# A change to a kernel

A Trainium2 kernel in raw Bass. Each change is traced through the code before it is run; then its result is given, and at the end why.

## The inputs

From the reference program:

~~~python
kernel_name = 'mk_adj_preln_d1_adj_r2_bb32ed'
_drawn_inputs = setup_inputs
def setup_inputs(seed: int=0):
    np.random.seed(seed)
    _w = jnp.asarray
    def _rec_inputs():
        import jax
        import jax.numpy as jnp
        _gk = jax.random.key(seed)
        x = -8.776e-05 + 1 * jax.random.normal(jax.random.fold_in(_gk, 1), (10000, 128), jnp.float32)
        _a = jax.random.bernoulli(jax.random.fold_in(_gk, 2), 0.0016, (10000, 10000))
        _a = jnp.logical_or(_a, jnp.eye(10000, dtype=bool))
        _af = _a.astype(jnp.float32)
        _af = _af * jax.random.uniform(jax.random.fold_in(_gk, 3), (10000, 10000), jnp.float32, 0.05, 1)
        adj = _af
        return (x, adj)
    x, adj = _rec_inputs()
    def _L0_gnn_setup():
        import jax, jax.numpy as jnp
        import numpy as np
        N_USER = 10000
        N_ITEM = 10000
        HID = 128
        key = jax.random.key(seed)
        k1, k2, k3, k4, k5, k6, k7 = jax.random.split(key, 7)
        scale = 1.0 / np.sqrt(HID)
        return {'user_feat': jax.random.normal(k1, (N_USER, HID), dtype=jnp.float32), 'item_feat': jax.random.normal(k2, (N_ITEM, HID), dtype=jnp.float32), 'adj': jax.random.uniform(k3, (N_USER, N_ITEM), dtype=jnp.float32), 'W_item': jax.random.uniform(k4, (HID, HID), dtype=jnp.float32, minval=-scale, maxval=scale), 'b_item': jax.random.uniform(k5, (HID,), dtype=jnp.float32, minval=-scale, maxval=scale), 'W_user': jax.random.uniform(k6, (HID, HID), dtype=jnp.float32, minval=-scale, maxval=scale), 'b_user': jax.random.uniform(k7, (HID,), dtype=jnp.float32, minval=-scale, maxval=scale)}
    _L0_gnn_all = _L0_gnn_setup()
    _L0_gnn_in = {k: v for k, v in _L0_gnn_all.items() if k in ('item_feat', 'W_item', 'b_item', 'W_user', 'b_user')}
    del _L0_gnn_all
    return {'x': x, 'adj': adj, 'L0_gnn_item_feat': _L0_gnn_in['item_feat'], 'L0_gnn_W_item': _L0_gnn_in['W_item'], 'L0_gnn_b_item': _L0_gnn_in['b_item'], 'L0_gnn_W_user': _L0_gnn_in['W_user'], 'L0_gnn_b_user': _L0_gnn_in['b_user']}
def setup_inputs(seed=0):
    import zlib
    import numpy as np
    out = dict(_drawn_inputs(seed))
    spreads = {}
    factors = {}
    for name, (base, spread) in spreads.items():
        noise = np.random.default_rng([zlib.crc32(name.encode()), seed]).standard_normal(out[name].shape)
        drawn = base * np.exp(spread * noise) if base else spread * noise
        out[name] = jnp.asarray(drawn.astype(out[name].dtype))
    for name, factor in factors.items():
        out[name] = (out[name] * factor).astype(out[name].dtype)
    return out
~~~

## The kernel

This version passes the check below.

~~~python
from contextlib import ExitStack
import concourse.bass as bass
from concourse import mybir
P = 128
N_USER = 10000
N_ITEM = 10000
HID = 128
EPS = 1e-5
ACC_BANKS = 4
BANK_PITCH = 512
SLOT_W = ACC_BANKS * BANK_PITCH
BANK_W = 512
GROUP_W = ACC_BANKS * BANK_W
GROUPS = -(-N_USER // GROUP_W)
LAST_BANK_W = N_USER - (GROUPS * ACC_BANKS - 1) * BANK_W
BLOCK = 32
SLICES = HID // BLOCK
UNIT_BLOCKS = BANK_W // BLOCK
GROUP_BLOCKS = GROUP_W // BLOCK
WARM_BLOCKS = P // BLOCK
RING_GAP = 96
CHUNKS = N_ITEM // P
REM = N_ITEM - CHUNKS * P
A_SLOTS = 6
S_SLOTS = 3
LOADS = CHUNKS // A_SLOTS
SPLITS = CHUNKS // S_SLOTS
ROWS_BLOCK = 32
REM_AFTER = 2
TRIO = 3
TRIOS = CHUNKS // TRIO
TRIO_W = TRIO * P
H_BANKS = 2
LEAD = 2
ITEM_SLOTS = 2
PIECE_TRIOS = A_SLOTS // TRIO
PIECES = TRIOS // PIECE_TRIOS
PIECE_W = PIECE_TRIOS * TRIO_W
UNITS = ACC_BANKS
BODY = 12
H_REM_AT = 3 * BODY
REM_AT = H_REM_AT + 4
FREE = 1
SPLIT_TILES = 9
ROWS_AT = 5
PARTS = ACC_BANKS - 1
WARM_FIRST = 5
WARM_THEN = 8
assert 0 < LAST_BANK_W <= BANK_W <= BANK_PITCH and BANK_W % BLOCK == 0 and SLICES * BLOCK == P
assert CHUNKS % S_SLOTS == 0 and CHUNKS % A_SLOTS == 0 and CHUNKS % TRIO == 0 and A_SLOTS % TRIO == 0
assert PIECES * PIECE_TRIOS == TRIOS and PIECES == LOADS
assert REM < ROWS_BLOCK and ACC_BANKS * ROWS_BLOCK <= P
F32 = mybir.dt.float32
F32R = mybir.dt.float32r
ALU = mybir.AluOpType
ACT = mybir.ActivationFunctionType
AX_X = mybir.AxisListType.X
SUM_AT = 14
SUM_EVERY = 2
MEAN_AT = 23
CENTRE_AT = 26
SQUARE_AT = 29
SUM_SQUARES_AT = 30
EVERY = 5
VAR_AT = 48
EPS_AT = 51
SQRT_AT = 54
ROOT_AT = 55
NORM_AT = 57
USER_AT = 59
X_AT = 14
AHEAD = 2
def unit_at(c, at, every):
    k, rest = divmod(c - at, every)
    return k if rest == 0 and 0 <= k < UNITS else None
def bank_w(g, k):
    return LAST_BANK_W if g == GROUPS - 1 and k == ACC_BANKS - 1 else BANK_W
def blocks(g, k):
    return slice(k * UNIT_BLOCKS, k * UNIT_BLOCKS + -(-bank_w(g, k) // BLOCK))
def group_w(g):
    return sum(bank_w(g, k) for k in range(ACC_BANKS))
def graph_layer(nc, adj_tiles, adj_rem, ones_row, item_t, x_slices, x_t, mean_of, w_item_t, b_item_rows, w_user_t, b_user, out_t):
    with ExitStack() as ctx:
        def sb(name, shape, dt=F32):
            return ctx.enter_context(nc.sbuf_tensor(name, shape, dt))
        def sem(name):
            return ctx.enter_context(nc.semaphore(name))
        wi = sb("wi", [P, HID])
        wu = sb("wu", [P, HID])
        bi = sb("bi", [P, HID])
        sb("gap", [P, RING_GAP])
        hi_ring = sb("hi_ring", [P, S_SLOTS, SLOT_W], F32R)
        lo_ring = sb("lo_ring", [P, S_SLOTS, SLOT_W], F32R)
        h_hi = sb("h_hi", [P, CHUNKS, HID], F32R)
        h_lo = sb("h_lo", [P, CHUNKS, HID], F32R)
        a_ring = sb("a_ring", [P, A_SLOTS, SLOT_W])
        a_rem = sb("a_rem", [P, BANK_W])
        h_rem = sb("h_rem", [P, HID])
        items = sb("items", [P, ITEM_SLOTS, PIECE_W])
        items_rem = sb("items_rem", [P, REM])
        h_full = sb("h_full", [P, H_BANKS, TRIO, HID])
        h_full_rem = sb("h_full_rem", [REM, HID])
        spread = sb("spread", [P, P])
        y = sb("y", [P, ACC_BANKS, BANK_W])
        rows = sb("rows", [P, GROUP_BLOCKS, BLOCK])
        normed_t = sb("normed_t", [P, UNIT_BLOCKS, BLOCK])
        squares = normed_t
        stat = sb("stat", [P, 5, GROUP_BLOCKS])
        sums, var, std, inv, root = (stat[:, i, :] for i in range(5))
        banks = [[ctx.enter_context(nc.psum_tensor(f"acc{half}{k}", [P, 512], F32)) for k in range(ACC_BANKS)] for half in range(2)]
        h_banks, h_rem_bank, warm_bank = banks[1][2:4], banks[1][1], banks[1][0]
        def acc_of(g):
            return banks[g % 2]
        def means_of(g):
            return banks[(g + 1) % 2][0][:, 0:GROUP_BLOCKS]
        def variances_of(g):
            return banks[(g + 1) % 2][0][:, GROUP_BLOCKS:2 * GROUP_BLOCKS]
        bias_loaded = sem("bias_loaded")
        w_item_loaded = sem("w_item_loaded")
        user_loaded = sem("user_loaded")
        item_loaded = [sem(f"item_loaded{i}") for i in range(ITEM_SLOTS)]
        item_first_loaded = sem("item_first_loaded")
        item_rem_loaded = sem("item_rem_loaded")
        a_loaded = [sem(f"a_loaded{s}") for s in range(A_SLOTS)]
        part_hi = sem("part_hi")
        part_lo = sem("part_lo")
        rem_loaded = sem("rem_loaded")
        ones_loaded = sem("ones_loaded")
        rows_loaded = [sem(f"rows_loaded{k}") for k in range(UNITS)]
        warm_set = sem("warm_set")
        spread_loaded = sem("spread_loaded")
        h_done = sem("h_done")
        h_summed = sem("h_summed")
        h_hi_set = sem("h_hi_set")
        h_lo_set = sem("h_lo_set")
        h_rem_done = sem("h_rem_done")
        h_rem_summed = sem("h_rem_summed")
        rem_set = sem("rem_set")
        hi_written = sem("hi_written")
        lo_written = [sem(f"lo_written{s}") for s in range(A_SLOTS)]
        chunk_used = [sem(f"chunk_used{s}") for s in range(S_SLOTS)]
        acc_done = sem("acc_done")
        y_ready = [sem(f"y_ready{k}") for k in range(ACC_BANKS)]
        stored = sem("stored")
        last_stored = sem("last_stored")
        rem_used = sem("rem_used")
        chain = sem("chain")
        summed = sem("summed")
        mean_ready = sem("mean_ready")
        centred_ready = sem("centred_ready")
        squares_ready = sem("squares_ready")
        squares_summed = sem("squares_summed")
        variance_done = sem("variance_done")
        var_ready = sem("var_ready")
        std_ready = sem("std_ready")
        root_ready = sem("root_ready")
        normed_ready = sem("normed_ready")
        normed_t_ready = sem("normed_t_ready")
        user_done = sem("user_done")
        x_loaded = sem("x_loaded")
        block = ctx.enter_context(nc.Block())
        @block.sync
        def _(sp):
            def load_piece(piece):
                slot = piece % ITEM_SLOTS
                if piece >= ITEM_SLOTS:
                    sp.wait_ge(h_done, PIECE_TRIOS * (piece - ITEM_SLOTS + 1))
                sp.dma_start(items[:, slot, :], item_t[:, piece * PIECE_W:(piece + 1) * PIECE_W]).then_inc(item_loaded[slot], 16)
            def load_tile(g, c):
                s, turn = c % A_SLOTS, g * LOADS + c // A_SLOTS
                if turn > 0:
                    sp.wait_ge(lo_written[s], turn)
                sp.dma_start(a_ring[:, s, 0:group_w(g)], adj_tiles[g * CHUNKS + c, :, 0:group_w(g)]).then_inc(a_loaded[s], 16)
            def load_rem(g):
                if g > 0:
                    sp.wait_ge(rem_used, g)
                for k in range(ACC_BANKS):
                    row = k * ROWS_BLOCK
                    sp.dma_start(a_rem[row:row + REM, 0:bank_w(g, k)], adj_rem[g * ACC_BANKS + k, :, 0:bank_w(g, k)]).then_inc(rem_loaded, 16)
            def store(k):
                sp.wait_ge(y_ready[k], GROUPS)
                sp.dma_start(out_t[GROUPS - 1, :, k, 0:bank_w(GROUPS - 1, k)], y[:, k, 0:bank_w(GROUPS - 1, k)]).then_inc(last_stored, 16)
            sp.dma_start(items[:, 0, 0:TRIO_W], item_t[:, 0:TRIO_W]).then_inc(item_first_loaded, 16)
            load_tile(0, 0)
            sp.dma_start(items[:, 0, TRIO_W:PIECE_W], item_t[:, TRIO_W:PIECE_W]).then_inc(item_loaded[0], 16)
            load_tile(0, 1)
            load_tile(0, 2)
            load_piece(1)
            for c in range(3, A_SLOTS):
                load_tile(0, c)
            sp.dma_start(items_rem[:, :], item_t[:, CHUNKS * P:N_ITEM]).then_inc(item_rem_loaded, 16)
            sp.dma_start(wu[:, :], w_user_t).then_inc(user_loaded, 16)
            sp.dma_start(spread[:, :], mean_of).then_inc(spread_loaded, 16)
            for k in range(ACC_BANKS):
                row = k * ROWS_BLOCK + REM
                sp.dma_start(h_rem[row:row + 1, :], b_user).then_inc(user_loaded, 16)
                sp.dma_start(a_rem[row:row + 1, :], ones_row).then_inc(ones_loaded, 16)
            for g in range(GROUPS):
                for turn in range(LOADS):
                    if turn == REM_AFTER:
                        load_rem(g)
                    if g == 0 and 1 <= turn < PIECES - 1:
                        load_piece(turn + 1)
                    for s in range(A_SLOTS):
                        if g > 0 or turn > 0:
                            load_tile(g, turn * A_SLOTS + s)
            for k in range(ACC_BANKS):
                store(k)
            sp.wait_ge(last_stored, 16 * ACC_BANKS)
        @block.gpsimd
        def _(pool):
            nc.gpsimd.memset(normed_t[:, 0:WARM_BLOCKS, :], 1.0).then_inc(warm_set, 1)
            def load_rows(g, k):
                pool.dma_start(rows[:, blocks(g, k), :], x_slices[g, :, blocks(g, k), :]).then_inc(rows_loaded[k], 16)
            def load_x(g, k):
                pool.dma_start(y[:, k, 0:bank_w(g, k)], x_t[g, :, k, 0:bank_w(g, k)]).then_inc(x_loaded, 16)
            for g in range(GROUPS):
                if g > 0:
                    for k in range(ACC_BANKS):
                        pool.wait_ge(y_ready[k], g)
                        pool.dma_start(out_t[g - 1, :, k, :], y[:, k, :]).then_inc(stored, 16)
                    pool.wait_ge(stored, g * (16 * ACC_BANKS))
                if g == 0:
                    for k in range(UNITS):
                        pool.wait_ge(hi_written, ROWS_AT + EVERY * k)
                        load_rows(0, k)
                for k in range(UNITS):
                    pool.wait_ge(hi_written, g * CHUNKS + X_AT + k * BODY)
                    load_x(g, k)
                if g + 1 < GROUPS:
                    for k in range(UNITS):
                        pool.wait_ge(normed_t_ready, g * UNITS + k + 1)
                        load_rows(g + 1, k)
        @block.scalar
        def _(act):
            act.dma_start(wi[:, :], w_item_t).then_inc(w_item_loaded, 16)
            act.dma_start(bi[:, :], b_item_rows).then_inc(bias_loaded, 16)
            def tile_there(g, c):
                act.wait_ge(a_loaded[c % A_SLOTS], (g * LOADS + c // A_SLOTS + 1) * 16)
            def slot_free(g, c):
                uses = g * SPLITS + c // S_SLOTS
                if uses > 0:
                    act.wait_ge(chunk_used[c % S_SLOTS], uses)
            def round_hi(g, c):
                s, r = c % A_SLOTS, c % S_SLOTS
                tile_there(g, c)
                slot_free(g, c)
                nc.scalar.copy(hi_ring[:, r, 0:group_w(g)], a_ring[:, s, 0:group_w(g)]).then_inc(hi_written, 1)
            def round_part(c, k):
                s, r = c % A_SLOTS, c % S_SLOTS
                if k == 0:
                    tile_there(0, c)
                    slot_free(0, c)
                cols = slice(k * BANK_W, (k + 1) * BANK_W)
                nc.scalar.copy(hi_ring[:, r, cols], a_ring[:, s, cols]).then_inc(part_hi if k < PARTS else hi_written, 1)
            def h_round_hi(trio):
                act.wait_ge(h_summed, trio + 1)
                nc.scalar.copy(h_hi[:, trio * TRIO:(trio + 1) * TRIO, :], h_full[:, trio % H_BANKS, :, :]).then_inc(h_hi_set, 1)
            def h_rem_round():
                act.wait_ge(h_rem_summed, 1)
                for k in range(ACC_BANKS):
                    row = k * ROWS_BLOCK
                    nc.scalar.copy(h_rem[row:row + REM, :], h_full_rem[:, :]).then_inc(rem_set, 1)
            def square(g, k):
                u, b = g * UNITS + k, blocks(g, k)
                n = b.stop - b.start
                act.wait_ge(centred_ready, u + 1)
                if k > 0:
                    act.wait_ge(squares_summed, u)
                elif g > 0:
                    act.wait_ge(user_done, u)
                nc.scalar.activation(squares[:, 0:n, :], rows[:, b, :], ACT.Square).then_inc(squares_ready, 1)
            def root_of_var(g):
                act.wait_ge(var_ready, g + 1)
                nc.scalar.activation(std, var, ACT.Sqrt).then_inc(std_ready, 1)
            for g in range(GROUPS):
                for c in range(CHUNKS):
                    if g == 0 and c < SPLIT_TILES:
                        for part in range(ACC_BANKS):
                            if c == 0 and part == 0:
                                h_round_hi(0)
                            round_part(c, part)
                    else:
                        round_hi(g, c)
                    if g == 0 and c in (1, 4):
                        h_round_hi(1 if c == 1 else 2)
                    if g == 0 and c % TRIO == 0 and c >= 2 * TRIO and c // TRIO + 1 < TRIOS:
                        h_round_hi(c // TRIO + 1)
                    if g == 0 and c == REM_AT:
                        h_rem_round()
                    k = unit_at(c, SQUARE_AT, EVERY)
                    if k is not None:
                        square(g, k)
                    if c == SQRT_AT:
                        root_of_var(g)
        @block.vector
        def _(dve):
            def subtract_lo(g, c):
                s, r = c % A_SLOTS, c % S_SLOTS
                dve.wait_ge(hi_written, g * CHUNKS + c + 1)
                n = group_w(g)
                nc.vector.tensor_tensor(lo_ring[:, r, 0:n], a_ring[:, s, 0:n], hi_ring[:, r, 0:n], ALU.subtract).then_inc(lo_written[s], 1)
            def subtract_part(c, k):
                s, r = c % A_SLOTS, c % S_SLOTS
                if k < PARTS:
                    dve.wait_ge(part_hi, c * PARTS + k + 1)
                else:
                    dve.wait_ge(hi_written, c + 1)
                cols = slice(k * BANK_W, (k + 1) * BANK_W)
                nc.vector.tensor_tensor(lo_ring[:, r, cols], a_ring[:, s, cols], hi_ring[:, r, cols],
                                        ALU.subtract).then_inc(part_lo if k < PARTS else lo_written[s], 1)
            def h_add_bias(trio):
                dve.wait_ge(h_done, trio + 1)
                nc.vector.tensor_tensor(h_full[:, trio % H_BANKS, :, :],
                                        h_banks[trio % H_BANKS][:, 0:TRIO_W].rearrange("p (c d) -> p c d", d=HID),
                                        bi[:, :].unsqueeze(1).broadcast_to([P, TRIO, HID]), ALU.add).then_inc(h_summed, 1)
            def h_subtract_lo(trio):
                dve.wait_ge(h_hi_set, trio + 1)
                nc.vector.tensor_tensor(h_lo[:, trio * TRIO:(trio + 1) * TRIO, :], h_full[:, trio % H_BANKS, :, :],
                                        h_hi[:, trio * TRIO:(trio + 1) * TRIO, :], ALU.subtract).then_inc(h_lo_set, 1)
            def h_rem_add_bias():
                dve.wait_ge(h_rem_done, 1)
                nc.vector.tensor_tensor(h_full_rem[:, :], h_rem_bank[0:REM, 0:HID], bi[0:REM, :], ALU.add).then_inc(h_rem_summed, 1)
            def sum_rows(g, k):
                b = blocks(g, k)
                dve.wait_ge(rows_loaded[k], 16 * (g + 1))
                nc.vector.reduce_sum(sums[:, b], rows[:, b, :], AX_X).then_inc(summed, 1)
            def wide(b):
                return [P, b.stop - b.start, BLOCK]
            def centre(g, k):
                b = blocks(g, k)
                dve.wait_ge(mean_ready, g + 1)
                nc.vector.tensor_tensor(rows[:, b, :], rows[:, b, :], means_of(g)[:, b].unsqueeze(2).broadcast_to(wide(b)),
                                        ALU.subtract).then_inc(centred_ready, 1)
            def sum_squares(g, k):
                u, b = g * UNITS + k, blocks(g, k)
                n = b.stop - b.start
                dve.wait_ge(squares_ready, u + 1)
                nc.vector.reduce_sum(sums[:, b], squares[:, 0:n, :], AX_X).then_inc(squares_summed, 1)
            def add_eps(g):
                n = blocks(g, UNITS - 1).stop
                dve.wait_ge(variance_done, g + 1)
                nc.vector.tensor_scalar(var[:, 0:n], variances_of(g)[:, 0:n], EPS, None, ALU.add).then_inc(var_ready, 1)
            steps = 4
            def root_step(g):
                dve.wait_ge(std_ready, g + 1)
                nc.vector.reciprocal(inv, std).then_inc(chain, 1)
                dve.wait_ge(chain, g * steps + 1)
                nc.vector.tensor_tensor(root, inv, var, ALU.mult).then_inc(chain, 1)
                dve.wait_ge(chain, g * steps + 2)
                nc.vector.tensor_tensor(inv, root, std, ALU.add).then_inc(chain, 1)
                dve.wait_ge(chain, g * steps + 3)
                nc.vector.tensor_scalar(root, inv, 0.5, None, ALU.mult).then_inc(chain, 1)
                dve.wait_ge(chain, g * steps + 4)
                nc.vector.reciprocal(inv, root).then_inc(root_ready, 1)
            def norm(g, k):
                u, b = g * UNITS + k, blocks(g, k)
                n = b.stop - b.start
                dve.wait_ge(root_ready, g + 1)
                nc.vector.scalar_tensor_tensor(out=rows[:, b, :], in0=rows[:, b, :], scalar=0.0,
                                               in1=inv[:, b].unsqueeze(2).broadcast_to(wide(b)), op0=ALU.max,
                                               op1=ALU.mult).then_inc(normed_ready, 1)
                dve.wait_ge(normed_ready, u + 1)
                if k > 0:
                    dve.wait_ge(user_done, u)
                nc.vector.transpose(normed_t[:, 0:n, :], rows[:, b, :]).then_inc(normed_t_ready, 1)
            def empty(g, k):
                cols = y[:, k, 0:bank_w(g, k)]
                dve.wait_ge(x_loaded, 16 * ACC_BANKS * (g + 1))
                if k < PARTS:
                    dve.wait_ge(acc_done, g * PARTS + k + 1)
                else:
                    dve.wait_ge(chunk_used[(CHUNKS - 1) % S_SLOTS], (g + 1) * SPLITS)
                nc.vector.scalar_tensor_tensor(out=cols, in0=acc_of(g)[k][:, 0:bank_w(g, k)], scalar=0.0, in1=cols,
                                               op0=ALU.max, op1=ALU.add).then_inc(y_ready[k], 1)
            dve.wait_ge(bias_loaded, 16)
            h_add_bias(0)
            for g in range(GROUPS):
                for c in range(CHUNKS):
                    if g == 0 and c < SPLIT_TILES:
                        for part in range(ACC_BANKS):
                            if c == 0 and part == 0:
                                h_subtract_lo(0)
                            subtract_part(c, part)
                            if c == 1 and part == 1:
                                h_add_bias(1)
                    else:
                        subtract_lo(g, c)
                    if g == 0:
                        if c == 2:
                            h_subtract_lo(1)
                        if c == 3:
                            h_add_bias(2)
                        if c == 4:
                            h_subtract_lo(2)
                            h_add_bias(3)
                        if c % TRIO == 0 and c >= 2 * TRIO and c // TRIO + 1 < TRIOS:
                            h_subtract_lo(c // TRIO + 1)
                        if c % TRIO == 1 and c >= 2 * TRIO and c // TRIO + LEAD < TRIOS:
                            h_add_bias(c // TRIO + LEAD)
                        if c == H_REM_AT + 1:
                            h_rem_add_bias()
                    elif c == AHEAD - 1:
                        empty(g - 1, 0)
                        empty(g - 1, 1)
                    elif c == AHEAD:
                        empty(g - 1, 2)
                        empty(g - 1, 3)
                    if c == EPS_AT:
                        add_eps(g)
                    if c == ROOT_AT:
                        root_step(g)
                    for at, every, step in ((SUM_AT, SUM_EVERY, sum_rows), (CENTRE_AT, EVERY, centre),
                                            (SUM_SQUARES_AT, EVERY, sum_squares), (NORM_AT, EVERY, norm)):
                        k = unit_at(c, at, every)
                        if k is not None:
                            step(g, k)
            for k in range(ACC_BANKS):
                empty(GROUPS - 1, k)
        @block.tensor
        def _(pe):
            def warm(times):
                for _ in range(times):
                    warm_in = normed_t[:, 0:WARM_BLOCKS, :].rearrange("p b i -> p (b i)")
                    nc.tensor.matmul(warm_bank[:, 0:P], warm_in, warm_in, start=True, stop=True, skip_group_check=True)
            def h_trio(trio):
                piece, part = divmod(trio, PIECE_TRIOS)
                slot, bank = piece % ITEM_SLOTS, h_banks[trio % H_BANKS]
                if trio == 0:
                    pe.wait_ge(item_first_loaded, 16)
                else:
                    pe.wait_ge(item_loaded[slot], 16 * (piece // ITEM_SLOTS + 1))
                if trio >= H_BANKS:
                    pe.wait_ge(h_summed, trio - H_BANKS + 1)
                for m in range(TRIO):
                    at = part * TRIO_W + m * P
                    last = nc.tensor.matmul(bank[:, m * HID:(m + 1) * HID], items[:, slot, at:at + P], wi[:, :],
                                            start=(m == 0), stop=True, skip_group_check=True)
                last.then_inc(h_done, 1)
            def h_rem_product():
                pe.wait_ge(item_rem_loaded, 16)
                nc.tensor.matmul(h_rem_bank[0:REM, 0:HID], items_rem[:, :], wi[:, :],
                                 start=True, stop=True, skip_group_check=True).then_inc(h_rem_done, 1)
            def mean_product(g):
                n = blocks(g, UNITS - 1).stop
                if g > 0:
                    pe.wait_ge(y_ready[0], g)
                if g == 0:
                    pe.wait_ge(spread_loaded, 16)
                pe.wait_ge(summed, UNITS * (g + 1))
                nc.tensor.matmul(means_of(g)[:, 0:n], spread[:, :], sums[:, 0:n], start=True, stop=True,
                                 skip_group_check=True).then_inc(mean_ready, 1)
            def variance_product(g):
                n = blocks(g, UNITS - 1).stop
                pe.wait_ge(squares_summed, UNITS * (g + 1))
                nc.tensor.matmul(variances_of(g)[:, 0:n], spread[:, :], sums[:, 0:n], start=True, stop=True,
                                 skip_group_check=True).then_inc(variance_done, 1)
            def user_product(g, k):
                if (g, k) == (0, 0):
                    pe.wait_ge(user_loaded, 16 + 16 * ACC_BANKS)
                pe.wait_ge(normed_t_ready, g * UNITS + k + 1)
                columns = normed_t[:, :, :].rearrange("p b i -> p (b i)")[:, 0:bank_w(g, k)]
                nc.tensor.matmul(acc_of(g)[k][:, 0:bank_w(g, k)], wu[:, :], columns, start=False, stop=False,
                                 skip_group_check=True).then_inc(user_done, 1)
            def left_over(g):
                if g == 0:
                    pe.wait_ge(rem_set, ACC_BANKS)
                    pe.wait_ge(ones_loaded, 16 * ACC_BANKS)
                pe.wait_ge(rem_loaded, (g + 1) * (16 * ACC_BANKS))
                for k in range(ACC_BANKS):
                    rows_k = slice(k * ROWS_BLOCK, k * ROWS_BLOCK + REM + 1)
                    last = nc.tensor.matmul(acc_of(g)[k][:, 0:bank_w(g, k)], h_rem[rows_k, :], a_rem[rows_k, 0:bank_w(g, k)],
                                            start=False, stop=False, skip_group_check=True)
                last.then_inc(rem_used, 1)
            def tile(g, c):
                s, r, acc = c % A_SLOTS, c % S_SLOTS, acc_of(g)
                split = g == 0 and c < SPLIT_TILES
                for k in range(ACC_BANKS):
                    if split and k < PARTS:
                        pe.wait_ge(part_hi, c * PARTS + k + 1)
                    elif split or k == 0:
                        pe.wait_ge(hi_written, g * CHUNKS + c + 1)
                    if c == 0 and g > 1:
                        pe.wait_ge(y_ready[k], g - 1)
                    cols = slice(k * BANK_W, k * BANK_W + bank_w(g, k))
                    hi, lo = hi_ring[:, r, cols], lo_ring[:, r, cols]
                    nc.tensor.matmul(acc[k][:, 0:bank_w(g, k)], h_lo[:, c, :], hi, start=(c == 0), stop=False, skip_group_check=True)
                    nc.tensor.matmul(acc[k][:, 0:bank_w(g, k)], h_hi[:, c, :], hi, start=False, stop=False, skip_group_check=True)
                    if split and k < PARTS:
                        pe.wait_ge(part_lo, c * PARTS + k + 1)
                    elif split or k == 0:
                        pe.wait_ge(lo_written[s], g * LOADS + c // A_SLOTS + 1)
                    last = nc.tensor.matmul(acc[k][:, 0:bank_w(g, k)], h_hi[:, c, :], lo, start=False, stop=(c == CHUNKS - 1),
                                            skip_group_check=True)
                    if k == PARTS:
                        last.then_inc(chunk_used[r], 1)
                    elif c == CHUNKS - 1:
                        last.then_inc(acc_done, 1)
            pe.wait_ge(warm_set, 1)
            warm(WARM_FIRST)
            pe.wait_ge(w_item_loaded, 16)
            h_trio(0)
            warm(WARM_THEN)
            for g in range(GROUPS):
                if g > 0:
                    pe.wait_ge(normed_t_ready, g * UNITS)
                if g == 1:
                    pe.wait_ge(h_summed, TRIOS)
                    pe.wait_ge(h_rem_summed, 1)
                for c in range(CHUNKS):
                    if g == 0:
                        if c == 1:
                            h_trio(1)
                        if c in (TRIO, TRIO + 1):
                            h_trio(c - 1)
                        if c % TRIO == 0 and c >= 2 * TRIO and c // TRIO + LEAD < TRIOS:
                            h_trio(c // TRIO + LEAD)
                        if c == H_REM_AT:
                            h_rem_product()
                    if c == MEAN_AT:
                        mean_product(g)
                    if c == VAR_AT:
                        variance_product(g)
                    k = unit_at(c, USER_AT, EVERY)
                    if k is not None:
                        user_product(g, k)
                    if c == REM_AT:
                        left_over(g)
                    if g == 0 and c % TRIO == 0:
                        pe.wait_ge(h_lo_set, c // TRIO + 1)
                    tile(g, c)
def kernel(x, adj, L0_gnn_item_feat, L0_gnn_W_item, L0_gnn_b_item, L0_gnn_W_user, L0_gnn_b_user):
    import numpy as np
    import concourse.bacc as bacc
    from concourse.bass_utils import run_bass_kernel_spmd
    x, adj = np.asarray(x), np.asarray(adj)
    full = CHUNKS * P
    tiles = np.zeros((GROUPS * GROUP_W, CHUNKS, P), np.float32)
    tiles[:N_USER] = adj[:, :full].reshape(N_USER, CHUNKS, P)
    left = np.zeros((GROUPS * GROUP_W, REM), np.float32)
    left[:N_USER] = adj[:, full:]
    x_padded = np.zeros((GROUPS * GROUP_W, HID), np.float32)
    x_padded[:N_USER] = x
    arrays = {
        "adj_tiles": tiles.reshape(GROUPS, GROUP_W, CHUNKS, P).transpose(0, 2, 3, 1).reshape(GROUPS * CHUNKS, P, GROUP_W),
        "adj_rem": left.reshape(GROUPS * ACC_BANKS, BANK_W, REM).transpose(0, 2, 1),
        "ones_row": np.ones((1, BANK_W), np.float32),
        "item_t": np.asarray(L0_gnn_item_feat).T,
        "x_slices": x_padded.reshape(GROUPS, GROUP_BLOCKS, BLOCK, SLICES, BLOCK).transpose(0, 3, 2, 1, 4).reshape(GROUPS, P, GROUP_BLOCKS, BLOCK),
        "x_t": x_padded.reshape(GROUPS, ACC_BANKS, BANK_W, HID).transpose(0, 3, 1, 2),
        "mean_of": np.tile(np.eye(BLOCK, dtype=np.float32) / HID, (SLICES, SLICES)),
        "w_item_t": np.asarray(L0_gnn_W_item).T,
        "b_item_rows": np.tile(np.asarray(L0_gnn_b_item).reshape(1, HID), (P, 1)),
        "w_user_t": np.asarray(L0_gnn_W_user).T,
        "b_user": np.asarray(L0_gnn_b_user).reshape(1, HID),
    }
    nc = bacc.Bacc("TRN2", target_bir_lowering=False, num_devices=1)
    given, args = {}, []
    for name, a in arrays.items():
        a = np.ascontiguousarray(a)
        given[f"in_{name}"] = a
        args.append(nc.dram_tensor(f"in_{name}", a.shape, mybir.dt.from_np(a.dtype), kind="ExternalInput").ap())
    out_t = nc.dram_tensor("out_t", (GROUPS, HID, ACC_BANKS, BANK_W), F32, kind="ExternalOutput").ap()
    graph_layer(nc, *args, out_t)
    r = run_bass_kernel_spmd(nc, [given], core_ids=[0])
    return np.ascontiguousarray(r.results[0]["out_t"].transpose(0, 2, 3, 1).reshape(GROUPS * GROUP_W, HID)[:N_USER])
~~~

## The check

Each version is built for the chip and then run in the instruction-level simulator with its race detector on. The run must end, and the outputs must be finite and agree with the reference within bounds. A version can fail by a data race, a semaphore race, a deadlock, NaN or inf, wrong values, a read of memory that it has not written, or a refusal by the build. The simulator fills memory that was never written with NaN and refuses most reads of bytes that still belong to an earlier tile.

## Change 1, to the kernel above

~~~diff
--- before.py
+++ after.py
@@ -41,11 +41,12 @@
 H_REM_AT = 3 * BODY
 REM_AT = H_REM_AT + 4
 FREE = 1
-SPLIT_TILES = 9
+QUARTERED = 2
+HALVED = 12
 ROWS_AT = 5
 PARTS = ACC_BANKS - 1
 WARM_FIRST = 5
-WARM_THEN = 8
+WARM_THEN = 4
 assert 0 < LAST_BANK_W <= BANK_W <= BANK_PITCH and BANK_W % BLOCK == 0 and SLICES * BLOCK == P
 assert CHUNKS % S_SLOTS == 0 and CHUNKS % A_SLOTS == 0 and CHUNKS % TRIO == 0 and A_SLOTS % TRIO == 0
 assert PIECES * PIECE_TRIOS == TRIOS and PIECES == LOADS
@@ -77,17 +78,23 @@
     return LAST_BANK_W if g == GROUPS - 1 and k == ACC_BANKS - 1 else BANK_W
 def blocks(g, k):
     return slice(k * UNIT_BLOCKS, k * UNIT_BLOCKS + -(-bank_w(g, k) // BLOCK))
+def parts_of(g, c):
+    if g > 0 or c >= QUARTERED + HALVED:
+        return 1
+    return ACC_BANKS if c < QUARTERED else ACC_BANKS // 2
+def parts_before(c):
+    return sum(parts_of(0, i) - 1 for i in range(c))
 def group_w(g):
     return sum(bank_w(g, k) for k in range(ACC_BANKS))
-def graph_layer(nc, adj_tiles, adj_rem, ones_row, item_t, x_slices, x_t, mean_of, w_item_t, b_item_rows, w_user_t, b_user, out_t):
+def graph_layer(nc, adj_tiles, adj_rem, ones_row, item_t, x_slices, x_t, mean_of, w_item_and_bias, w_user_t, b_user, out_t):
     with ExitStack() as ctx:
         def sb(name, shape, dt=F32):
             return ctx.enter_context(nc.sbuf_tensor(name, shape, dt))
         def sem(name):
             return ctx.enter_context(nc.semaphore(name))
-        wi = sb("wi", [P, HID])
+        wi_bi = sb("wi_bi", [P, 2, HID])
+        wi, bi = wi_bi[:, 0, :], wi_bi[:, 1, :]
         wu = sb("wu", [P, HID])
-        bi = sb("bi", [P, HID])
         sb("gap", [P, RING_GAP])
         hi_ring = sb("hi_ring", [P, S_SLOTS, SLOT_W], F32R)
         lo_ring = sb("lo_ring", [P, S_SLOTS, SLOT_W], F32R)
@@ -115,7 +122,6 @@
             return banks[(g + 1) % 2][0][:, 0:GROUP_BLOCKS]
         def variances_of(g):
             return banks[(g + 1) % 2][0][:, GROUP_BLOCKS:2 * GROUP_BLOCKS]
-        bias_loaded = sem("bias_loaded")
         w_item_loaded = sem("w_item_loaded")
         user_loaded = sem("user_loaded")
         item_loaded = [sem(f"item_loaded{i}") for i in range(ITEM_SLOTS)]
@@ -129,6 +135,11 @@
         rows_loaded = [sem(f"rows_loaded{k}") for k in range(UNITS)]
         warm_set = sem("warm_set")
         spread_loaded = sem("spread_loaded")
+        h_first_done = sem("h_first_done")
+        h_first_summed = sem("h_first_summed")
+        h_first_hi_set = sem("h_first_hi_set")
+        h_first_lo_set = sem("h_first_lo_set")
+        a_half_loaded = sem("a_half_loaded")
         h_done = sem("h_done")
         h_summed = sem("h_summed")
         h_hi_set = sem("h_hi_set")
@@ -181,7 +192,9 @@
                 sp.wait_ge(y_ready[k], GROUPS)
                 sp.dma_start(out_t[GROUPS - 1, :, k, 0:bank_w(GROUPS - 1, k)], y[:, k, 0:bank_w(GROUPS - 1, k)]).then_inc(last_stored, 16)
             sp.dma_start(items[:, 0, 0:TRIO_W], item_t[:, 0:TRIO_W]).then_inc(item_first_loaded, 16)
-            load_tile(0, 0)
+            for half, landed in ((0, a_half_loaded), (1, a_loaded[0])):
+                cols = slice(half * GROUP_W // 2, (half + 1) * GROUP_W // 2)
+                sp.dma_start(a_ring[:, 0, cols], adj_tiles[0, :, cols]).then_inc(landed, 16)
             sp.dma_start(items[:, 0, TRIO_W:PIECE_W], item_t[:, TRIO_W:PIECE_W]).then_inc(item_loaded[0], 16)
             load_tile(0, 1)
             load_tile(0, 2)
@@ -233,8 +246,7 @@
                         load_rows(g + 1, k)
         @block.scalar
         def _(act):
-            act.dma_start(wi[:, :], w_item_t).then_inc(w_item_loaded, 16)
-            act.dma_start(bi[:, :], b_item_rows).then_inc(bias_loaded, 16)
+            act.dma_start(wi_bi[:, :, :], w_item_and_bias).then_inc(w_item_loaded, 16)
             def tile_there(g, c):
                 act.wait_ge(a_loaded[c % A_SLOTS], (g * LOADS + c // A_SLOTS + 1) * 16)
             def slot_free(g, c):
@@ -246,14 +258,23 @@
                 tile_there(g, c)
                 slot_free(g, c)
                 nc.scalar.copy(hi_ring[:, r, 0:group_w(g)], a_ring[:, s, 0:group_w(g)]).then_inc(hi_written, 1)
-            def round_part(c, k):
-                s, r = c % A_SLOTS, c % S_SLOTS
-                if k == 0:
+            def round_part(c, part, parts):
+                s, r, w = c % A_SLOTS, c % S_SLOTS, GROUP_W // parts
+                if c == 0 and part < parts // 2:
+                    act.wait_ge(a_half_loaded, 16)
+                elif c == 0 or part == 0:
                     tile_there(0, c)
                     slot_free(0, c)
-                cols = slice(k * BANK_W, (k + 1) * BANK_W)
-                nc.scalar.copy(hi_ring[:, r, cols], a_ring[:, s, cols]).then_inc(part_hi if k < PARTS else hi_written, 1)
+                cols = slice(part * w, (part + 1) * w)
+                nc.scalar.copy(hi_ring[:, r, cols], a_ring[:, s, cols]).then_inc(part_hi if part < parts - 1 else hi_written, 1)
+            def h_first_round_hi():
+                act.wait_ge(h_first_summed, 1)
+                nc.scalar.copy(h_hi[:, 0, :], h_full[:, 0, 0, :]).then_inc(h_first_hi_set, 1)
             def h_round_hi(trio):
+                if trio == 0:
+                    act.wait_ge(h_summed, 1)
+                    nc.scalar.copy(h_hi[:, 1:TRIO, :], h_full[:, 0, 1:TRIO, :]).then_inc(h_hi_set, 1)
+                    return
                 act.wait_ge(h_summed, trio + 1)
                 nc.scalar.copy(h_hi[:, trio * TRIO:(trio + 1) * TRIO, :], h_full[:, trio % H_BANKS, :, :]).then_inc(h_hi_set, 1)
             def h_rem_round():
@@ -275,11 +296,14 @@
                 nc.scalar.activation(std, var, ACT.Sqrt).then_inc(std_ready, 1)
             for g in range(GROUPS):
                 for c in range(CHUNKS):
-                    if g == 0 and c < SPLIT_TILES:
-                        for part in range(ACC_BANKS):
+                    parts = parts_of(g, c)
+                    if parts > 1:
+                        for part in range(parts):
                             if c == 0 and part == 0:
+                                h_first_round_hi()
+                            if c == 0 and part == 2:
                                 h_round_hi(0)
-                            round_part(c, part)
+                            round_part(c, part, parts)
                     else:
                         round_hi(g, c)
                     if g == 0 and c in (1, 4):
@@ -300,22 +324,36 @@
                 dve.wait_ge(hi_written, g * CHUNKS + c + 1)
                 n = group_w(g)
                 nc.vector.tensor_tensor(lo_ring[:, r, 0:n], a_ring[:, s, 0:n], hi_ring[:, r, 0:n], ALU.subtract).then_inc(lo_written[s], 1)
-            def subtract_part(c, k):
-                s, r = c % A_SLOTS, c % S_SLOTS
-                if k < PARTS:
-                    dve.wait_ge(part_hi, c * PARTS + k + 1)
+            def subtract_part(c, part, parts):
+                s, r, w = c % A_SLOTS, c % S_SLOTS, GROUP_W // parts
+                if part < parts - 1:
+                    dve.wait_ge(part_hi, parts_before(c) + part + 1)
                 else:
                     dve.wait_ge(hi_written, c + 1)
-                cols = slice(k * BANK_W, (k + 1) * BANK_W)
+                cols = slice(part * w, (part + 1) * w)
                 nc.vector.tensor_tensor(lo_ring[:, r, cols], a_ring[:, s, cols], hi_ring[:, r, cols],
-                                        ALU.subtract).then_inc(part_lo if k < PARTS else lo_written[s], 1)
+                                        ALU.subtract).then_inc(part_lo if part < parts - 1 else lo_written[s], 1)
+            def h_first_add_bias():
+                dve.wait_ge(h_first_done, 1)
+                nc.vector.tensor_tensor(h_full[:, 0, 0, :], h_rem_bank[:, 0:HID], bi, ALU.add).then_inc(h_first_summed, 1)
+            def h_first_subtract_lo():
+                dve.wait_ge(h_first_hi_set, 1)
+                nc.vector.tensor_tensor(h_lo[:, 0, :], h_full[:, 0, 0, :], h_hi[:, 0, :], ALU.subtract).then_inc(h_first_lo_set, 1)
             def h_add_bias(trio):
                 dve.wait_ge(h_done, trio + 1)
+                if trio == 0:
+                    nc.vector.tensor_tensor(h_full[:, 0, 1:TRIO, :], h_banks[0][:, HID:TRIO_W].rearrange("p (c d) -> p c d", d=HID),
+                                            bi.unsqueeze(1).broadcast_to([P, TRIO - 1, HID]), ALU.add).then_inc(h_summed, 1)
+                    return
                 nc.vector.tensor_tensor(h_full[:, trio % H_BANKS, :, :],
                                         h_banks[trio % H_BANKS][:, 0:TRIO_W].rearrange("p (c d) -> p c d", d=HID),
-                                        bi[:, :].unsqueeze(1).broadcast_to([P, TRIO, HID]), ALU.add).then_inc(h_summed, 1)
+                                        bi.unsqueeze(1).broadcast_to([P, TRIO, HID]), ALU.add).then_inc(h_summed, 1)
             def h_subtract_lo(trio):
                 dve.wait_ge(h_hi_set, trio + 1)
+                if trio == 0:
+                    nc.vector.tensor_tensor(h_lo[:, 1:TRIO, :], h_full[:, 0, 1:TRIO, :], h_hi[:, 1:TRIO, :],
+                                            ALU.subtract).then_inc(h_lo_set, 1)
+                    return
                 nc.vector.tensor_tensor(h_lo[:, trio * TRIO:(trio + 1) * TRIO, :], h_full[:, trio % H_BANKS, :, :],
                                         h_hi[:, trio * TRIO:(trio + 1) * TRIO, :], ALU.subtract).then_inc(h_lo_set, 1)
             def h_rem_add_bias():
@@ -373,16 +411,20 @@
                     dve.wait_ge(chunk_used[(CHUNKS - 1) % S_SLOTS], (g + 1) * SPLITS)
                 nc.vector.scalar_tensor_tensor(out=cols, in0=acc_of(g)[k][:, 0:bank_w(g, k)], scalar=0.0, in1=cols,
                                                op0=ALU.max, op1=ALU.add).then_inc(y_ready[k], 1)
-            dve.wait_ge(bias_loaded, 16)
+            dve.wait_ge(w_item_loaded, 16)
+            h_first_add_bias()
             h_add_bias(0)
             for g in range(GROUPS):
                 for c in range(CHUNKS):
-                    if g == 0 and c < SPLIT_TILES:
-                        for part in range(ACC_BANKS):
+                    parts = parts_of(g, c)
+                    if parts > 1:
+                        for part in range(parts):
                             if c == 0 and part == 0:
+                                h_first_subtract_lo()
+                            if c == 0 and part == 3:
                                 h_subtract_lo(0)
-                            subtract_part(c, part)
-                            if c == 1 and part == 1:
+                            subtract_part(c, part, parts)
+                            if c == 1 and part == parts // 2 - 1:
                                 h_add_bias(1)
                     else:
                         subtract_lo(g, c)
@@ -434,12 +476,15 @@
                     pe.wait_ge(h_summed, trio - H_BANKS + 1)
                 for m in range(TRIO):
                     at = part * TRIO_W + m * P
-                    last = nc.tensor.matmul(bank[:, m * HID:(m + 1) * HID], items[:, slot, at:at + P], wi[:, :],
-                                            start=(m == 0), stop=True, skip_group_check=True)
+                    out = h_rem_bank[:, 0:HID] if trio == 0 and m == 0 else bank[:, m * HID:(m + 1) * HID]
+                    last = nc.tensor.matmul(out, items[:, slot, at:at + P], wi,
+                                            start=(m == 0 or (trio, m) == (0, 1)), stop=True, skip_group_check=True)
+                    if trio == 0 and m == 0:
+                        last.then_inc(h_first_done, 1)
                 last.then_inc(h_done, 1)
             def h_rem_product():
                 pe.wait_ge(item_rem_loaded, 16)
-                nc.tensor.matmul(h_rem_bank[0:REM, 0:HID], items_rem[:, :], wi[:, :],
+                nc.tensor.matmul(h_rem_bank[0:REM, 0:HID], items_rem[:, :], wi,
                                  start=True, stop=True, skip_group_check=True).then_inc(h_rem_done, 1)
             def mean_product(g):
                 n = blocks(g, UNITS - 1).stop
@@ -474,11 +519,12 @@
                 last.then_inc(rem_used, 1)
             def tile(g, c):
                 s, r, acc = c % A_SLOTS, c % S_SLOTS, acc_of(g)
-                split = g == 0 and c < SPLIT_TILES
+                parts = parts_of(g, c)
                 for k in range(ACC_BANKS):
-                    if split and k < PARTS:
-                        pe.wait_ge(part_hi, c * PARTS + k + 1)
-                    elif split or k == 0:
+                    part, within = divmod(k, ACC_BANKS // parts)
+                    if within == 0 and part < parts - 1:
+                        pe.wait_ge(part_hi, parts_before(c) + part + 1)
+                    elif within == 0:
                         pe.wait_ge(hi_written, g * CHUNKS + c + 1)
                     if c == 0 and g > 1:
                         pe.wait_ge(y_ready[k], g - 1)
@@ -486,9 +532,9 @@
                     hi, lo = hi_ring[:, r, cols], lo_ring[:, r, cols]
                     nc.tensor.matmul(acc[k][:, 0:bank_w(g, k)], h_lo[:, c, :], hi, start=(c == 0), stop=False, skip_group_check=True)
                     nc.tensor.matmul(acc[k][:, 0:bank_w(g, k)], h_hi[:, c, :], hi, start=False, stop=False, skip_group_check=True)
-                    if split and k < PARTS:
-                        pe.wait_ge(part_lo, c * PARTS + k + 1)
-                    elif split or k == 0:
+                    if within == 0 and part < parts - 1:
+                        pe.wait_ge(part_lo, parts_before(c) + part + 1)
+                    elif within == 0:
                         pe.wait_ge(lo_written[s], g * LOADS + c // A_SLOTS + 1)
                     last = nc.tensor.matmul(acc[k][:, 0:bank_w(g, k)], h_hi[:, c, :], lo, start=False, stop=(c == CHUNKS - 1),
                                             skip_group_check=True)
@@ -526,7 +572,9 @@
                         user_product(g, k)
                     if c == REM_AT:
                         left_over(g)
-                    if g == 0 and c % TRIO == 0:
+                    if g == 0 and c == 0:
+                        pe.wait_ge(h_first_lo_set, 1)
+                    elif g == 0 and (c == 1 or c % TRIO == 0):
                         pe.wait_ge(h_lo_set, c // TRIO + 1)
                     tile(g, c)
 def kernel(x, adj, L0_gnn_item_feat, L0_gnn_W_item, L0_gnn_b_item, L0_gnn_W_user, L0_gnn_b_user):
@@ -549,8 +597,7 @@
         "x_slices": x_padded.reshape(GROUPS, GROUP_BLOCKS, BLOCK, SLICES, BLOCK).transpose(0, 3, 2, 1, 4).reshape(GROUPS, P, GROUP_BLOCKS, BLOCK),
         "x_t": x_padded.reshape(GROUPS, ACC_BANKS, BANK_W, HID).transpose(0, 3, 1, 2),
         "mean_of": np.tile(np.eye(BLOCK, dtype=np.float32) / HID, (SLICES, SLICES)),
-        "w_item_t": np.asarray(L0_gnn_W_item).T,
-        "b_item_rows": np.tile(np.asarray(L0_gnn_b_item).reshape(1, HID), (P, 1)),
+        "w_item_and_bias": np.stack([np.asarray(L0_gnn_W_item).T, np.tile(np.asarray(L0_gnn_b_item).reshape(1, HID), (P, 1))], axis=1),
         "w_user_t": np.asarray(L0_gnn_W_user).T,
         "b_user": np.asarray(L0_gnn_b_user).reshape(1, HID),
     }
~~~

### Trace

**Step 1. Hunks in order.**
- Constants: `SPLIT_TILES` goes; `QUARTERED = 2`, `HALVED = 12`; `WARM_THEN` becomes 4.
- `parts_of`, `parts_before` are new. The signature takes `w_item_and_bias`.
- SBUF: `wi_bi` [P, 2, HID] replaces `wi` and `bi`, which become views.
- Semaphores: `bias_loaded` goes; `h_first_done`, `h_first_summed`, `h_first_hi_set`, `h_first_lo_set`, `a_half_loaded` arrive.
- SP: tile 0 loads in two halves.
- ACT: one weight DMA; `round_part` takes parts; `h_first_round_hi`; `h_round_hi(0)` covers chunks 1 and 2.
- DVE: the same reshaping, with `h_first_add_bias` reading `h_rem_bank`.
- PE: the first product of trio 0 goes to `h_rem_bank`; waits are rewritten in `tile`; `h_lo_set` is also waited on at c = 1.
- Host: one stacked array.

**Step 2. Names, shapes, host order.** `np.stack([... .T, tile], axis=1)` gives (128, 2, 128), matching `wi_bi[:, :, :]`. The dict order ends `mean_of`, `w_item_and_bias`, `w_user_t`, `b_user`, which is the signature order. `wi` and `bi` are views of [128, 128]; `bi[0:REM, :]` still slices, and `bi.unsqueeze(1).broadcast_to([P, 2, HID])` has the shape of `h_full[:, 0, 1:3, :]`. SBUF bytes are unchanged (1024 per partition for the pair). No printed use of `SPLIT_TILES` or `bias_loaded` remains. Four more semaphores stay below the 256 on the core, of which some are reserved.

**Step 3. Who orders reads of wi and bi?** PE has `pe.wait_ge(w_item_loaded, 16)` before `h_trio(0)`; DVE now has the same wait. One DMA carries both matrices and adds 16, so the full count means both landed.

**Step 4. Split load of tile 0.** Half 0 is columns 0 to 1024, adding to `a_half_loaded`; half 1 is 1024 to 2048, adding to `a_loaded[0]`. With parts = 4 and w = 512, parts 0 and 1 read columns below 1024 after `a_half_loaded` reaches 16. Part 2 takes `elif c == 0 or part == 0` and waits for `a_loaded[0]` at 16; so does part 3. Could a later tile feed that count? Tile 6 into slot 0 waits for `lo_written[0]` at 1, which follows the last subtraction of tile 0, itself after `hi_written` 1 and so after the wait on half 1. Each count has one meaning. The refill also follows every read of slot 0, ACT's through `hi_written`.

**Step 5. Part counts.** `parts_of(0, c)` is 4, 4, then 2 for c = 2 to 13, then 1. `parts_before` is 0, 3, 6, 7, 8, up to 17 at c = 13.
- c = 1: ACT brings `part_hi` to 4, 5, 6; DVE waits 3+1, 3+2, 3+3 and then `hi_written` 2.
- c = 2: one increment, to 7; DVE waits 6+0+1 = 7, then `hi_written` 3.
- c = 13: increment to 18; the wait is 17+1 = 18.
- c = 14 takes `round_hi` and `subtract_lo`, on `hi_written` 15.

`part_lo` advances identically. Each semaphore is raised by one engine only, in queue order.

**Step 6. PE waits in tile.** For parts = 4, `divmod(k, 1)` gives part k. For parts = 2, `divmod(k, 2)`: k = 0 waits for `part_hi`, k = 1 has none but reads columns 512 to 1024, inside the first half already awaited; k = 2 waits for `hi_written`, k = 3 is inside the second half. For parts = 1, k = 0 waits for `hi_written` and the rest are covered. The lo waits follow the same pattern. In the last group, parts is 1 and `0 < 0` is false, so the widths of `group_w(4)` are untouched by the part code.

**Step 7. Ring reuse.** Does a halved tile overwrite a slot in use? For c = 3, slot 0, part 0 calls `slot_free`, which waits for `chunk_used[0]` at 1, raised by the last product of tile 0 at k = 3. Part 1 follows on ACT. DVE writes `lo_ring` only after `part_hi`, hence after the same release.

**Step 8. PSUM of trio 0.** m = 0 writes `banks[1][1]` columns 0 to 128 with start. m = 1 writes `banks[1][2]` columns 128 to 256 with start, since `(trio, m) == (0, 1)`. m = 2 has start false; the start at m = 1 cleared the bank's bits over all four quadrants, so it overwrites. Without the second start, stale bits would have mattered; here they do not. DVE reads `banks[1][1]` after `h_first_done` while PE may write `banks[1][2]` and `banks[1][0]`: different banks, so no collision. `h_add_bias(0)` reads `banks[1][2]` columns 128 to 384 after `h_done` 1, all written.

**Step 9. Next writers of those banks.** `h_rem_product` at c = 36 writes `banks[1][1]`. PE earlier passed `pe.wait_ge(h_first_lo_set, 1)`, which follows `h_first_hi_set`, which follows `h_first_summed`: the DVE read is over. `h_trio(2)` waits for `h_summed` 1 before `banks[1][2]` is rewritten.

**Step 10. h_full, h_hi, h_lo.** DVE's own read after write in `h_first_subtract_lo` is gated by `h_first_hi_set`, which ACT raises only after `h_first_summed`; a completion semaphore between these two dependent Vector instructions (the Trainium skill, "VectorE: DVE Perf Modes") is thus in the chain. `h_subtract_lo(0)` has the same chain through `h_hi_set`. `h_add_bias(2)` rewrites `h_full` slot 0 after both ACT reads were awaited. Tile 0 uses chunk 0 only, behind `h_first_lo_set`; c = 1 waits for `h_lo_set` 1, which covers chunks 1 and 2; c = 3 waits for 2. ACT writing `h_hi[:, 1:3]` during tile 0 touches other bytes.

**Step 11. Circular waits?** ACT: first rounding, parts 0 and 1, `h_round_hi(0)`, parts 2 and 3. DVE has both bias additions before its loop, so `h_summed` 1 needs only PE's `h_trio(0)`. DVE parts 0 to 2, then `h_subtract_lo(0)` on `h_hi_set` 1, which ACT issued before part 2. PE finishes tile 0, then `h_trio(1)` raises `h_done` to 2, releasing `h_add_bias(1)` after part 1 of tile 1; ACT's `h_round_hi(1)` follows all four parts of tile 1. At c = 3, `h_trio(2)` precedes tile 3 and releases `h_add_bias(2)`; at c = 4, `h_round_hi(2)` and `h_trio(3)` serve DVE's two steps. `load_piece(2)` waits for `h_done` 2, reached as before. No cycle appears.

**Step 12. Remaining places.** Fewer warm products still write `banks[1][0]` only, before `mean_product`. The operands in the changed lines all start at partition 0, so quadrant rules are not touched. The ones wait, remainder wait and `hi_written` thresholds on the Pool queue keep their values.

**Step 13. Weighing.** No fault was found. The riskiest new access is the borrowed `h_rem_bank` for chunk 0, closed by `pe.wait_ge(h_first_lo_set, 1)`; next is the missing m = 0 start in `h_banks[0]`, closed by `(trio, m) == (0, 1)`. The forecast is that this version will pass.

Verdict before the run: it passes the check (chance of passing: 93 in 100).

### Result

The version passed the check. It also gave the right result on a Trainium2 chip.

## Why change 1 passed

A near version failed with a data race:

~~~text
PsumBankConflict: PSUM bank conflict (core 0): DVE READ(acc12) and the earlier PE WRITE(acc12) both use PSUM bank 6, partitions 0-31, and nothing orders them: the earlier instruction is PE instruction #8 and engine DVE is only synchronized with PE instructions through #6.
Prior Instruction I-3610 :  PE Matmult out=[dt.float32@acc12_set+256:[[512, 128], [1, 128]]] in=[dt.float32@wi_bi_set:[[256, 128], [1, 128]], dt.float32@items_set+256:[[1536, 128], [1, 128]]] start_tensor_calc=False stop_tensor_calc=True tile_size=(128, 128) tile_position=(0, 0)  update:S[h_done]++1
[cut]
~~~

From that version to this one:

~~~diff
--- before.py
+++ after.py
@@ -336,5 +336,5 @@
             def h_first_add_bias():
                 dve.wait_ge(h_first_done, 1)
-                nc.vector.tensor_tensor(h_full[:, 0, 0, :], h_banks[0][:, 0:HID], bi, ALU.add).then_inc(h_first_summed, 1)
+                nc.vector.tensor_tensor(h_full[:, 0, 0, :], h_rem_bank[:, 0:HID], bi, ALU.add).then_inc(h_first_summed, 1)
             def h_first_subtract_lo():
                 dve.wait_ge(h_first_hi_set, 1)
@@ -477,6 +477,7 @@
                 for m in range(TRIO):
                     at = part * TRIO_W + m * P
-                    last = nc.tensor.matmul(bank[:, m * HID:(m + 1) * HID], items[:, slot, at:at + P], wi,
-                                            start=(m == 0), stop=True, skip_group_check=True)
+                    out = h_rem_bank[:, 0:HID] if trio == 0 and m == 0 else bank[:, m * HID:(m + 1) * HID]
+                    last = nc.tensor.matmul(out, items[:, slot, at:at + P], wi,
+                                            start=(m == 0 or (trio, m) == (0, 1)), stop=True, skip_group_check=True)
                     if trio == 0 and m == 0:
                         last.then_inc(h_first_done, 1)
~~~

The change lets DVE start on chunk 0 of trio 0 after `h_first_done`, while PE still computes chunks 1 and 2. That is safe only if chunk 0 lies in another bank. The line that keeps it right is `out = h_rem_bank[:, 0:HID] if trio == 0 and m == 0 else bank[:, m * HID:(m + 1) * HID]`: chunk 0 goes to `banks[1][1]`, the rest to `banks[1][2]`.

The near version read `h_banks[0][:, 0:HID]`. Its message names `acc12`, bank 6: the DVE read against the PE write at `acc12_set+256`, which carries `h_done` and so is m = 2. DVE was synchronized only through #6; that write is #8. The columns are disjoint, yet the bank and partitions are shared, and the PSUM page states that such an overlap raises `PSUM_COLLISION` and spoils reads.

Moving m = 0 away also removes the start that covered `bank`. `(trio, m) == (0, 1)` restores it, so m = 2 with start false finds clear bits and overwrites. `h_rem_bank` is free again before `h_rem_product`, because PE passes `pe.wait_ge(h_first_lo_set, 1)`, which follows the DVE read through `h_first_summed` and `h_first_hi_set`.

The trace in hindsight. The forecast was right. Step 8 decided it: it set the early DVE read against PE's next writes, found different banks, and found the second start. Step 9 closed the reuse of the borrowed bank. The counts in step 5 recompute: `parts_before(13)` is 6 + 11 = 17, and the wait at c = 13 is 18. The pass supports steps 4, 7 and 11, which closed the half load, ring reuse and circular waits; the chip run gave the right result too.

To carry over. When a semaphore is moved earlier so that a reader can start on part of a PSUM result, check that every later write of the same batch goes to another bank (or at least another quadrant) or waits for the read, and that each bank left behind still gets its own start.
